# A change to a kernel

A Trainium2 kernel in raw Bass. Each change is traced through the code before it is run; then its result is given, and at the end why.

## The inputs

From the reference program:

~~~python
kernel_name = 'mk_macaron_d1_jaxref_r8_0dc3fc'
~~~

The reference program's inputs, by name, type and shape:

~~~text
L0_attn_hidden_states: float32 [16, 256, 128]
L0_attn_Wq: float32 [128, 128]
L0_attn_Wk: float32 [128, 128]
L0_attn_Wv: float32 [128, 128]
L0_attn_Wo: float32 [128, 128]
L0_ffn_gate_w: float32 [8, 128]
L0_ffn_expert_bias: float32 [8]
L0_ffn_w1: float32 [8, 128, 352]
L0_ffn_w2: float32 [8, 352, 128]
L0_ffn_w3: float32 [8, 128, 352]
~~~

## The kernel

This version passes the check below. Parts that the changes do not touch are left out, as marked.

~~~python
from contextlib import ExitStack
import concourse.bass as bass
import numpy as np
from concourse import mybir
P = 128
BATCH, SEQ, D = 16, 256, 128
HEADS, HD = 16, 8
PAIRS = HEADS // 2
EXPERTS, HIDDEN, TOP_K = 8, 352, 2
TILES = BATCH * SEQ // P
HALVES = 2
TH = TILES // HALVES
NB = BATCH // HALVES
NT = TOP_K * TH + EXPERTS - 1
NP = TOP_K * TH // 2
NS = EXPERTS - 1
NL = NP + NS
HC = -(-HIDDEN // P)
HT = HIDDEN - (HC - 1) * P
WROW = 2 * HIDDEN + HC * D
WRING = 4
# ... lines 22 to 31 stand in the diff
ROWS = 64
F32, BF16, I32 = mybir.dt.float32, mybir.dt.bfloat16, mybir.dt.int32
ALU, ACT, AX = mybir.AluOpType, mybir.ActivationFunctionType, mybir.AxisListType
C_ID, C_BEFORE, C_ONES = 0, P, 2 * P
# ... lines 36 to 39 left out
C_PART = C_SEG + EXPERTS * TH
C_TOK = C_PART + 1
C_IOTA = C_TOK + KT
C_END = C_IOTA + P
def constants():
    c = np.zeros((P, C_END), np.float32)
    c[:, C_ID:C_ID + P] = np.eye(P)
    c[:, C_BEFORE:C_BEFORE + P] = np.triu(np.ones((P, P)), 1)
    c[:, C_ONES:C_ONES + P] = 1
    c[:, C_REV:C_STEP] = EXPERTS - np.arange(EXPERTS)
    c[:, C_STEP:C_TILE] = P * np.arange(TH)
    c[:, C_TILE:C_TILE + NP] = np.arange(NP)
# ... lines 52 to 58 stand in the diff
    if value > 0:
        eng.wait_ge(sem, value)
def aside(sides, i):
    for side, ticks, settle in sides:
        advance(side, ticks, i)
        if i == settle:
            for _ in side:
                pass
def advance(side, ticks, i):
    for _ in range(ticks(i)):
        next(side, None)
def build(nc, x, xt, wq, wk, wv, wo, gate, bias, experts, consts, out):
    with ExitStack() as ctx:
        def sb(name, shape, dt=F32):
            return ctx.enter_context(nc.sbuf_tensor(name, shape, dt))
        def sem(name):
            return ctx.enter_context(nc.semaphore(name))
        X = sb("X", [P, TILES, D])
        CT = sb("CT", [P, C_END])
        WR = sb("WR", [P, WRING, WROW])
# ... lines 79 to 82 left out
        stats6 = sb("stats6", [P, TH, 6])
        mean, var, rstd, rough = ([sb(f"{n}{h}", [P, TH]) for h in range(HALVES)]
                                  for n in ("mean", "var", "rstd", "rough"))
        shift = [sb(f"shift{h}", [P, TH]) for h in range(HALVES)]
        amean, arstd = sb("amean", [P, TILES]), sb("arstd", [P, TILES])
        msum, mdiff, msq, rr = (sb(n, [P, TH]) for n in ("msum", "mdiff", "msq", "rr"))
        half_power = sb("half_power", [P, TH])
        xn = sb("xn", [P, TH, D])
# ... lines 91 to 100 left out
        coef = sb("coef", [P, TOP_K, TH])
# ... lines 102 to 108 left out
        passed = sb("passed", [P, NL, EXPERTS])
        slot_f = sb("slot_f", [P, TOP_K, TH])
        slot = [sb(f"slot{h}", [P, TOP_K, TH], I32) for h in range(HALVES)]
        expert_f = sb("expert_f", [P, NL])
        expert = [sb(f"expert{h}", [P, NL], I32) for h in range(HALVES)]
# ... lines 114 to 133 stand in the diff
        xa, xaT = sb("xa", [P, 2, D]), sb("xaT", [P, SEQ])
        split = sb("split", [P, 2, 3, SEQ], BF16)
        resid = sb("resid", [P, 2, SEQ])
        QS = [sb(f"QS{q}", [P, PAIRS, SEQ], BF16) for q in range(3)]
        KS = [sb(f"KS{q}", [P, PAIRS, SEQ], BF16) for q in range(3)]
# ... lines 139 to 144 left out
        rsum, on = sb("rsum", [P, 2, HEADS]), sb("on", [P, 2, D])
# ... lines 146 to 148 left out
        PS = [banks[:, b, :] for b in range(8)]
        s_x = [sem(f"s_x{h}") for h in range(HALVES)]
        s_const = sem("s_const")
        s_wl = [sem(f"s_wl{r}") for r in range(WRING)]
        s_half = sem("s_half")
# ... lines 154 to 168 stand in the diff
        s_st = [sem(f"s_st{r}") for r in range(RING)]
        GC = 4
        s_gath = [[sem(f"s_gath{h}_{c}") for c in range(GC)] for h in range(HALVES)]
        s_comb = sem("s_comb")
        s_out = sem("s_out")
        s_xa, s_at, s_ate, s_qk, s_v, s_ve = (sem(n) for n in ("s_xa", "s_at", "s_ate", "s_qk", "s_v", "s_ve"))
        s_hi, s_res, s_mid, s_lo = (sem(n) for n in ("s_hi", "s_res", "s_mid", "s_lo"))
        s_wr = [sem(f"s_wr{q}") for q in range(2)]
        s_stack = [[sem(f"s_stack{q}_{c}") for c in range(2)] for q in range(3)]
        s_mrow = [sem(f"s_mrow{q}") for q in range(3)]
        s_s, s_max, s_nm, s_nmt, s_nmte = (sem(n) for n in ("s_s", "s_max", "s_nm", "s_nmt", "s_nmte"))
        s_sc, s_exp2, s_av, s_ove = (sem(n) for n in ("s_sc", "s_exp2", "s_av", "s_ove"))
        s_ot, s_on, s_ont, s_onte, s_proj, s_add = (sem(n) for n in ("s_ot", "s_on", "s_ont", "s_onte",
                                                                     "s_proj", "s_add"))
        s_wa, s_vzero = sem("s_wa"), sem("s_vzero")
        chain = [0]
        def link(eng, ins):
            chain[0] += 1
            ins.then_inc(s_dve, 1)
            eng.wait_ge(s_dve, chain[0])
        block = ctx.enter_context(nc.Block())
        def norm_stats(eng, h, tiles, mean):
            for t in range(0, TH, 4):
                for i in range(t, t + 4):
# ... lines 193 to 237 stand in the diff
            eng.wait_ge(s_lge, (1, 2, 2 + NB, 2 + BATCH)[g])
            over_e = lambda a: a.unsqueeze(2).to_broadcast([P, TH, EXPERTS])
            over_t = lambda a: a.unsqueeze(1).to_broadcast([P, TH, EXPERTS])
            rev = over_t(CT[:, C_REV:C_STEP])
            link(eng, eng.tensor_tensor(shifted[:], over_e(mean[h][:, :]), over_t(gsum), ALU.mult))
            half = raw[:, EXPERTS * (1 + h * TH):EXPERTS * (1 + (h + 1) * TH)].rearrange("p (t e) -> p t e", e=EXPERTS)
            link(eng, eng.tensor_tensor(shifted[:], half, shifted[:], ALU.subtract))
            yield
            link(eng, eng.tensor_tensor(logits[:], shifted[:], over_e(rstd[h][:, :]), ALU.mult))
# ... lines 247 to 253 stand in the diff
            link(eng, eng.reciprocal(total[:], total[:]))
            yield
            link(eng, eng.tensor_tensor(score[:], weight[:], over_e(total[:, :]), ALU.mult))
            link(eng, eng.tensor_tensor(biased[:], score[:], over_t(BIAS[:, :]), ALU.add))
# ... lines 258 to 270 left out
            link(eng, eng.tensor_tensor(taken[:].rearrange("p e t -> p t e"), chosen[:, 0], chosen[:, 1],
                                        ALU.add))
            eng.tensor_reduce(rowsum[:], taken[:], AX.X, ALU.add).then_inc(s_rowsum, 1)
            yield
            for k in range(TOP_K):
# ... lines 276 to 295 stand in the diff
            et = [P, EXPERTS, TH]
            link(eng, eng.tensor_tensor(over[:], counts.unsqueeze(2).to_broadcast(et),
                                        CT[:, C_STEP:C_TILE].unsqueeze(1).to_broadcast(et), ALU.is_gt))
            link(eng, eng.tensor_reduce(tiles_of[:], over[:], AX.X, ALU.add))
# ... lines 300 to 318 left out
            eng.scalar_tensor_tensor(limit[:], pairs_of[:], 2.0 * P, before, ALU.mult, ALU.subtract)\
               .then_inc(s_lgread, 1)
            eng.wait_ge(s_lgread, 2 * g + 1)
# ... lines 322 to 336 left out
            flat_slot = slot[h][:].rearrange("p k t -> p (k t)")
            eng.tensor_scalar(tile_of[:], flat_slot, 7, None, ALU.arith_shift_right).then_inc(s_slot, 1)
            eng.tensor_scalar(pos[:], flat_slot, P - 1, None, ALU.bitwise_and).then_inc(s_slot, 1)
            eng.wait_ge(s_slot, 2 * (g + 1))
# ... lines 341 to 362 stand in the diff
                link(eng, eng.tensor_tensor(passed[:, first:last, :],
                                            CT[:, C_TILE + first:C_TILE + last].unsqueeze(2).to_broadcast(ne),
                                            end[:, :].unsqueeze(1).to_broadcast(ne), ALU.is_ge))
            yield
# ... lines 367 to 383 stand in the diff
            flat = rows[:].rearrange("p k t d -> p (k t d)")
            if h == 0:
                eng.matmul(where[:, 0:EXPERTS], ones, GATE[:], start=True, stop=True)
            for i in range(TH):
                c = EXPERTS * (i + 1 - h)
                last = eng.matmul(where[:, c:c + EXPERTS], flat[:, (h * TH + i) * P:(h * TH + i + 1) * P], GATE[:],
# ... lines 390 to 396 stand in the diff
            wait(eng, s_lgread, 2 * g)
# ... lines 398 to 459 stand in the diff
                eng.wait_ge(s_lg, 2)
                for r in range(RING):
                    eng.wait_ge(s_st[r], stored((g + 1) * NL - 1 - (((g + 1) * NL - 1 - r) % RING)))
            if n % (KT // GC) == 0:
                wait(eng, s_comb, GC * (g - 1) + n * GC // KT + 1)
            eng.indirect_dma_start(rows[:, k, t, :], None, slots_out[h],
                                   bass.IndirectOffsetOnAxis(ap=slot[h][:, k, t:t + 1], axis=0))\
               .then_inc(s_gath[h][t * GC // TH], 16)
        def combine_part(eng, g, h, c):
            per = TH // GC
            eng.wait_ge(s_gath[h][c], 16 * TOP_K * per * (g // HALVES + 1))
            a, b = (rows[:, k, c * per:(c + 1) * per, :] for k in range(TOP_K))
            xc = X[:, h * TH + c * per:h * TH + (c + 1) * per, :]
            link(eng, eng.tensor_tensor(a, a, b, ALU.add))
            eng.scalar_tensor_tensor(xc, a, 0.5, xc, ALU.mult, ALU.add).then_inc(s_comb, 1)
# ... lines 475 to 478 left out
        def expert_sync(eng, first, last):
            lag = 2
            def weights(i):
                g, l, w, row = load_of(i)
# ... lines 483 to 485 left out
                wait(eng, s_y, i - WRING + 1)
                eng.dma_start(WR[:, i % WRING, :], experts[bass.ds(e, 1), :, :].squeeze(0))\
                   .then_inc(s_wl[i % WRING], 16)
            def rows_out(i):
                g, l, w, row = load_of(i)
# ... lines 491 to 494 left out
            for i in range(first, last + lag + 2):
                if i < last:
                    weights(i)
                if i - lag - 2 >= first:
                    rows_out(i - lag - 2)
# ... lines 500 to 506 stand in the diff
                done.then_inc(s_xt, 1)
            def up(i):
                g, l, w, row = load_of(i)
                n, x, r = w * P, xeT[:, i % 2, 0:w * P], i % WRING
                eng.wait_ge(s_wl[r], 16 * (i // WRING + 1))
                eng.wait_ge(s_xte, i + 1)
                wait(eng, s_act, i - 1)
                for c in range(HC - 1):
                    done = eng.matmul(PS[2 + 2 * (i % 2)][:, c * n:(c + 1) * n], WR[:, r, c * P:(c + 1) * P], x,
                                      start=True, stop=True)
                done.then_inc(s_u1, 1)
                wait(eng, s_hidtail, i)
                for k in range(2):
                    done = eng.matmul(PS[6][0:HT, k * n:(k + 1) * n],
                                      WR[:, r, (k + 1) * HIDDEN - HT:(k + 1) * HIDDEN], x, start=True, stop=True)
                done.then_inc(s_tail, 1)
                wait(eng, s_hid, i - 1)
                for c in range(HC - 1):
                    done = eng.matmul(PS[3 + 2 * (i % 2)][:, c * n:(c + 1) * n],
                                      WR[:, r, HIDDEN + c * P:HIDDEN + (c + 1) * P], x, start=True, stop=True)
                done.then_inc(s_u3, 1)
            def down(i):
                g, l, w, row = load_of(i)
                eng.wait_ge(s_hidtail, i + 1)
                eng.wait_ge(s_hid, i + 1)
                wait(eng, s_ye, i)
                for a in range(w):
                    for c in range(HC):
                        k = P if c < HC - 1 else HT
                        done = eng.matmul(PS[1][:, a * D:(a + 1) * D],
# ... lines 537 to 539 left out
                done.then_inc(s_y, 1)
# ... lines 541 to 549 left out
        def expert_scalar(eng, first, last, *sides):
            def turned(i):
                g, l, w, row = load_of(i)
                eng.wait_ge(s_xt, i + 1)
                wait(eng, s_u3, i - 1)
                eng.copy(xeT[:, i % 2, 0:w * P], PS[0][:, 0:w * P]).then_inc(s_xte, 1)
            turned(first)
            for i in range(first, last + 1):
                if i < last:
                    g, l, w, row = load_of(i)
                    n = w * P
                    eng.wait_ge(s_u1, i + 1)
                    wait(eng, s_hid, i - 1)
# ... lines 563 to 567 left out
                if i > first:
                    g, l, w, row = load_of(i - 1)
                    r = (i - 1) % RING
                    eng.wait_ge(s_y, i)
                    wait(eng, s_st[r], stored(i - 1 - RING))
# ... lines 573 to 589 stand in the diff
                wait(eng, s_y, i - 1)
                eng.tensor_tensor(hidT[0:HT, i % 2, 2 * n:3 * n], PS[6][0:HT, n:2 * n], act1[0:HT, i % 2, 2 * n:3 * n],
                                  ALU.mult).then_inc(s_hidtail, 1)
                eng.wait_ge(s_u3, i + 1)
                eng.wait_ge(s_act, i + 1)
                eng.tensor_tensor(hidT[:, i % 2, 0:2 * n], PS[3 + 2 * (i % 2)][:, 0:2 * n], act1[:, i % 2, 0:2 * n],
                                  ALU.mult).then_inc(s_hid, 1)
                aside(sides, i)
        scale = float(HD) ** -0.5
# ... lines 599 to 601 left out
        def attention_tensor(eng, side, ticks):
            for n in range(-3, BATCH + 1):
                ahead, nxt, now, done = (0 <= n + 3 < BATCH, 0 <= n + 1 < BATCH, 0 <= n < BATCH, 0 <= n - 1 < BATCH)
                for u in range(PAIRS):
# ... lines 606 to 619 left out
                    if ahead and u == 0:
                        m = n + 3
                        eng.wait_ge(s_xa, 2 * (m + 1))
                        wait(eng, s_ve, m)
                        wait(eng, s_nmte, n + 1)
# ... lines 625 to 727 left out
        def attention_scalar(eng, side, ticks):
            for n in range(-3, BATCH + 1):
                ahead, nxt, now, done = (0 <= n + 3 < BATCH, 0 <= n + 1 < BATCH, 0 <= n < BATCH, 0 <= n - 1 < BATCH)
                for u in range(PAIRS):
                    if now:
                        wait(eng, s_av, PAIRS // 2 * n + u // 2 - 1)
                        for k in range(2):
                            f = 2 * (PAIRS * n + u) + k
                            eng.wait_ge(s_sc, f + 1)
                            eng.activation(PT[:, u % 4, 1 - k].rearrange("p t n -> p (t n)"), PS[f % 3], ACT.Exp,
                                           scale=scale).then_inc(s_exp2, 1)
# ... lines 739 to 753 left out
                    if u == 2 and ahead:
# ... lines 755 to 758 left out
                        wait(eng, s_av, PAIRS // 2 * n)
# ... lines 760 to 763 left out
                    if u == 3 and nxt:
# ... lines 765 to 767 left out
                        eng.copy(nmT[:], PS[6][0:4 * PAIRS, :].bitcast(BF16)[:, 0:SEQ]).then_inc(s_nmte, 1)
                    if u == 6 and done:
                        eng.wait_ge(s_ont, n)
                        wait(eng, s_proj, n - 1)
# ... lines 772 to 777 left out
        def raw_read(eng, m):
            eng.wait_ge(s_lg, m + 3)
            c = EXPERTS * (1 + 2 * m)
            eng.copy(raw[:, c:c + 2 * EXPERTS], PS[6][:, SEQ:SEQ + 2 * EXPERTS]).then_inc(s_lge, 1)
        def read_values(eng, n, i):
            eng.wait_ge(s_av, PAIRS // 2 * n + 2 * (i + 1))
            wait(eng, s_ot, 2 * n)
            eng.copy(oT[:, 2 * i:2 * i + 2, :].rearrange("p c n -> p (c n)"), PS[5][:, :]).then_inc(s_ove, 1)
        def normed_pair(eng, n):
            wait(eng, s_at, n)
            for i in range(2):
# ... lines 789 to 795 stand in the diff
                for u in range(PAIRS):
                    if u == 2 and ahead:
                        eng.wait_ge(s_hi, n + 4)
                        eng.tensor_tensor(resid[:], PS[6][:, :].rearrange("p (s n) -> p s n", s=2),
                                          split[:, :, 0, :], ALU.subtract).then_inc(s_res, 1)
                    todo = maxima_of(n, u)
                    if todo is not None:
                        m, pair = todo
                        for e in range(2):
                            f = 2 * (PAIRS * m + pair) + e
                            eng.wait_ge(s_s, f + 1)
                            if pair == 0 and e == 0:
                                wait(eng, s_nm, m)
                            eng.tensor_reduce(mx[:, :, e, pair], PS[3 + e][:, :].rearrange("p (q n) -> p q n", q=2),
                                              AX.X, ALU.max).then_inc(s_max, 1)
                    if u == 2 and ahead:
                        eng.wait_ge(s_mid, n + 4)
                        eng.tensor_tensor(split[:, :, 2, :], resid[:], split[:, :, 1, :], ALU.subtract).then_inc(s_lo, 1)
                    if u == 2 and nxt:
                        eng.wait_ge(s_max, 2 * PAIRS * (n + 2))
                        wait(eng, s_nmt, n + 1)
# ... lines 817 to 819 left out
                        eng.scalar_tensor_tensor(n4[:, :, 1, :], m4, -1.0, n4[:, :, 0, :], ALU.mult,
                                                 ALU.subtract).then_inc(s_nm, 1)
                    if u in (4, 5) and done:
                        qt = u - 4
                        eng.wait_ge(s_ot, 2 * n - 1 + qt)
                        sums = PS[6][:, :].rearrange("p (a c) -> p a c", c=32)
                        link(eng, eng.reciprocal(rsum[:, qt, :], sums[:, :, HD]))
                        wait(eng, s_ont, n - 1)
                        eng.tensor_tensor(on[:, qt, :].rearrange("p (a d) -> p a d", d=HD), sums[:, :, 0:HD],
                                          rsum[:, qt, :].unsqueeze(2).to_broadcast([P, HEADS, HD]),
                                          ALU.mult).then_inc(s_on, 1)
                    if u == 6 and 0 <= n + 4 < BATCH:
                        normed_pair(eng, n + 4)
                    if u == 7 and done:
                        eng.wait_ge(s_proj, n)
# ... lines 835 to 841 stand in the diff
                    stack(eng, n + 2, 0)
                    stack(eng, n + 2, 1)
                if 0 <= n + 1 < BATCH:
                    m = n + 1
                    eng.wait_ge(s_nmte, m + 1)
                    for t in range(2):
                        eng.dma_start(QS[m % 3][STACK + t:STACK + t + ROWS + 1:ROWS],
                                      nmT[2 * PAIRS * t:2 * PAIRS * (t + 1), :]).then_inc(s_mrow[m % 3], 16)
                if n + 3 < BATCH:
# ... lines 851 to 856 left out
                    for s, reps in ((0, 2), (1, 3)):
                        parts = 6 // reps
                        eng.dma_start(flat[s, :, 0:6, :].rearrange("c (a b) n -> c a (b n)", a=reps),
                                      split[:, s, 0:parts, :].rearrange("c b n -> c (b n)").unsqueeze(1)
                                      .to_broadcast([P, reps, parts * SEQ])).then_inc(s_wr[w], 16)
                    eng.dma_start(flat[0, :, 6, :], split[:, 0, 0, :]).then_inc(s_wr[w], 16)
                    eng.dma_start(flat[1, :, 6, :], split[:, 1, 2, :]).then_inc(s_wr[w], 16)
        def stack(eng, m, c):
            q, w = m % 3, m % 2
            eng.wait_ge(s_wr[w], 64 * (m // 2 + 1))
            wait(eng, s_sc, 2 * (PAIRS * (m - 3) + 4 * (c + 1)))
            pairs = slice(4 * c, 4 * c + 4)
            for e in range(2):
                for side, dst in ((0, QS[q]), (1, KS[q])):
# ... lines 871 to 876 stand in the diff
            sp.dma_start(X[:, 0:TH, :], xv[:, 0:TH, :]).then_inc(s_x[0], 16)
            sp.dma_start(CT[:], consts).then_inc(s_const, 16)
            turned_x = rows[:].rearrange("p k t d -> p (k t d)")
# ... lines 880 to 882 left out
            sp.dma_start(BIAS[:], bias.partition_broadcast(P)).then_inc(s_const, 16)
            sp.dma_start(X[:, TH:TILES, :], xv[:, TH:TILES, :]).then_inc(s_x[1], 16)
# ... lines 885 to 891 left out
            for h in range(HALVES):
                for c in range(GC):
                    tiles = slice(h * TH + c * TH // GC, h * TH + (c + 1) * TH // GC)
                    sp.wait_ge(s_comb, GC * (HALVES + h) + c + 1)
                    sp.dma_start(ov[:, tiles, :], X[:, tiles, :]).then_inc(s_out, 16)
            sp.wait_ge(s_out, 16 * HALVES * GC)
        @block.gpsimd
        def _(pool):
            pool.memset(half_power[:], -0.5).then_inc(s_half, 1)
# ... lines 901 to 906 left out
            for q in range(4):
                pool.memset(V1[q][:, :, :, HD:32], 0.0).then_inc(s_vzero, 1)
            pool.wait_ge(s_vzero, 10)
# ... lines 910 to 954 stand in the diff
            act.copy(raw[:, 0:EXPERTS * (TH + 1)], PS[7][:, 0:EXPERTS * (TH + 1)]).then_inc(s_lge, 1)
            act.wait_ge(s_lg, 2)
            act.copy(raw[:, EXPERTS * (TH + 1):], PS[0][:, 0:EXPERTS * TH]).then_inc(s_lge, 1)
# ... lines 958 to 964 stand in the diff
            for _ in side:
                pass
            expert_scalar(act, HALVES * NL, 2 * HALVES * NL, (route_scalar(act, 3), early(2), 3 * NL - 2))
        @block.tensor
        def _(pe):
# ... lines 970 to 972 left out
            for _ in route_tensor(pe, 0):
                pass
            pe.wait_ge(s_lge, 2)
            expert_tensor(pe, 0, HALVES * NL, (route_tensor(pe, 1), early(0), NL - 2))
# ... lines 977 to 983 stand in the diff
            for _ in side:
                pass
            pe.wait_ge(s_exp2, 2 * PAIRS * BATCH)
            pe.wait_ge(s_ove, 2 * BATCH)
            pe.wait_ge(s_add, BATCH)
            pe.wait_ge(s_lge, BATCH + 2)
            expert_tensor(pe, HALVES * NL, 2 * HALVES * NL, (route_tensor(pe, 3), early(2), 3 * NL - 2))
        @block.vector
# ... lines 992 to 1021 stand in the diff
                pass
def chained(*programs):
    for p in programs:
        yield from p
def kernel(L0_attn_hidden_states, L0_attn_Wq, L0_attn_Wk, L0_attn_Wv, L0_attn_Wo, L0_ffn_gate_w,
# ... lines 1027 to 1034 left out
    def by_expert(w1, w2, w3):
# ... lines 1036 to 1039 left out
        for c in range(HC):
            part = w2[:, c * P:(c + 1) * P, :]
# ... lines 1042 to 1058 left out
~~~

## The check

Each version is built for the chip and then run in the instruction-level simulator with its race detector on. The run must end, and the outputs must be finite and agree with the reference within bounds. A version can fail by a data race, a semaphore race, a deadlock, NaN or inf, wrong values, a read of memory that it has not written, or a refusal by the build. The simulator fills memory that was never written with NaN and refuses most reads of bytes that still belong to an earlier tile. The race detector takes semaphore waits and drains, with what follows from them, as order. Queue order serves between TensorE's matmuls and transposes, except in the row-tile case below; on another engine it does not order a compute instruction's write after an earlier compute instruction's read, whatever the distance. It also counts as data races, when nothing orders them, two engines on one PSUM bank and 32-partition quadrant, reads included; two matmuls from different row tiles of one tiling mode into one bank and quadrant; and two Pool instructions in which different Q7 cores both read or both write the same 16 partitions, the cores being counted from each operand's start partition. A wait on an engine's compute instruction covers its earlier compute instructions. Most reads of SBUF or PSUM bytes last written under another tensor's name are refused, padding included.

## Change 1, to the kernel above

~~~diff
--- before.py
+++ after.py
@@ -22,10 +22,10 @@
 LN_EPS = 1e-5
 FAR = 1e30
 TWO_ONES = float(np.uint32(0x3F803F80).view(np.float32))
-SIDE = PAIRS * (NB + 1 - 2)
 RG = TH // 4
 RING = 4
-XR = 12
+XR = 16
+LEAD = 5
 KT = TOP_K * TH
 NTERM = 7
 STACK = HD * NTERM
@@ -52,7 +52,7 @@
     c[:, C_TILE + NP:C_SEG] = np.arange(NS)
     c[:, C_SEG:C_PART] = np.tile(np.arange(TH) > 0, EXPERTS)
     c[:, C_PART] = np.arange(P)
-    c[:, C_TOK:C_IOTA] = np.tile(P * (1 + np.arange(TH)), TOP_K)
+    c[:, C_TOK:C_IOTA] = P * (1 + np.arange(KT))
     c[:, C_IOTA:C_END] = np.arange(P)
     return c
 def wait(eng, sem, value):
@@ -114,20 +114,20 @@
         rows = sb("rows", [P, TOP_K, TH, D])
         pos, tile_of = sb("pos", [P, KT], I32), sb("tile_of", [P, KT], I32)
         posb, tileb = sb("posb", [P, KT], BF16), sb("tileb", [P, KT], BF16)
-        partb, rest = sb("partb", [P, 3, KT], BF16), sb("rest", [P, KT])
-        iota = sb("iota", [P, P], BF16)
-        hot = sb("hot", [P, KT, P], BF16)
-        there = sb("there", [P, KT, NT], BF16)
-        brow = sb("brow", [P, 5, KT, NT], BF16)
-        id_f, sum_f = sb("id_f", [P, NT]), sb("sum_f", [P, NT])
+        factor, offset = sb("factor", [P, TOP_K, TH]), sb("offset", [P, TOP_K, TH])
+        tokb = sb("tokb", [P, KT], BF16)
+        count = sb("count", [P, P, KT], BF16)
+        hot = sb("hot", [P, P, KT], BF16)
+        there = sb("there", [P, NT, KT], BF16)
+        brow = sb("brow", [P, 2, NT, KT], BF16)
+        id_f = sb("id_f", [P, NT])
         idx = [sb(f"idx{h}", [P, NT], I32) for h in range(HALVES)]
-        sc = [sb(f"sc{h}", [P, NT]) for h in range(HALVES)]
         xe = sb("xe", [P, XR, 2, D])
         xeT = sb("xeT", [P, 2, 2 * P])
         act1 = sb("act1", [P, 2, HC * 2 * P])
         hidT = sb("hidT", [P, 2, HC * 2 * P])
         ye = sb("ye", [P, RING, 2, D])
-        normed_rows = [nc.dram_tensor(f"normed_rows{h}", [TH * P, D], F32).ap() for h in range(HALVES)]
+        routed_rows = [nc.dram_tensor(f"routed_rows{h}", [TOP_K * TH * P, D], F32).ap() for h in range(HALVES)]
         slots_out = [nc.dram_tensor(f"slots_out{h}", [NT * P, D], F32).ap() for h in range(HALVES)]
         WQ, WK, WV, WO = (sb(n, [P, D]) for n in ("WQ", "WK", "WV", "WO"))
         identb = sb("identb", [P, P], BF16)
@@ -154,15 +154,15 @@
         s_dve = sem("s_dve")
         s_var, s_pow = sem("s_var"), sem("s_pow")
         s_xr, s_rt, s_rte, s_lg = sem("s_xr"), sem("s_rt"), sem("s_rte"), sem("s_lg")
-        s_lge, s_rstd = sem("s_lge"), sem("s_rstd")
+        s_lge = sem("s_lge")
         s_xtr = [sem(f"s_xtr{h}") for h in range(HALVES)]
         s_shift, s_exp = sem("s_shift"), sem("s_exp")
         s_rowsum, s_count = sem("s_rowsum"), sem("s_count")
         s_slot, s_expert, s_lgread = sem("s_slot"), sem("s_expert"), sem("s_lgread")
-        s_xn = [sem(f"s_xn{h}") for h in range(HALVES)]
+        s_coef = sem("s_coef")
+        s_xn = [sem(f"s_xn{c}") for c in range(RG)]
         s_hot, s_inv, s_idx = sem("s_hot"), sem("s_inv"), sem("s_idx")
         s_xe = [sem(f"s_xe{r}") for r in range(XR)]
-        s_scaled = sem("s_scaled")
         s_xt, s_xte, s_u1, s_tail, s_u3 = sem("s_xt"), sem("s_xte"), sem("s_u1"), sem("s_tail"), sem("s_u3")
         s_act, s_acttail, s_hid, s_hidtail = sem("s_act"), sem("s_acttail"), sem("s_hid"), sem("s_hidtail")
         s_y, s_ye = sem("s_y"), sem("s_ye")
@@ -193,45 +193,44 @@
                     chain[0] += 1
                     eng.bn_stats(stats6[:, i, :], tiles[:, i, :]).then_inc(s_dve, 1)
                 yield
-            yield from norm_sums(eng, h, mean)
-        def norm_sums(eng, h, mean):
+            yield from norm_sums(eng, h, slice(0, TH), mean)
+        def norm_sums(eng, h, t, mean):
             eng.wait_ge(s_dve, chain[0])
-            link(eng, eng.tensor_tensor(msum[:], stats6[:, :, 1], stats6[:, :, 4], ALU.add))
-            link(eng, eng.tensor_tensor(mdiff[:], stats6[:, :, 1], stats6[:, :, 4], ALU.subtract))
-            link(eng, eng.tensor_tensor(var[h][:], stats6[:, :, 2], stats6[:, :, 5], ALU.add))
-            yield
-            link(eng, eng.tensor_scalar(mean, msum[:], 0.5, None, ALU.mult))
-            link(eng, eng.scalar_tensor_tensor(msq[:], mdiff[:], 0.25, mdiff[:], ALU.mult, ALU.mult))
-            link(eng, eng.tensor_scalar(var[h][:], var[h][:], 1.0 / D, LN_EPS, ALU.mult, ALU.add))
-            eng.tensor_tensor(var[h][:], var[h][:], msq[:], ALU.add).then_inc(s_var, 1)
-            yield
-        def norm_root(eng, n, h, rstd, done=None):
+            link(eng, eng.tensor_tensor(msum[:, t], stats6[:, t, 1], stats6[:, t, 4], ALU.add))
+            link(eng, eng.tensor_tensor(mdiff[:, t], stats6[:, t, 1], stats6[:, t, 4], ALU.subtract))
+            link(eng, eng.tensor_tensor(var[h][:, t], stats6[:, t, 2], stats6[:, t, 5], ALU.add))
+            yield
+            link(eng, eng.tensor_scalar(mean, msum[:, t], 0.5, None, ALU.mult))
+            link(eng, eng.scalar_tensor_tensor(msq[:, t], mdiff[:, t], 0.25, mdiff[:, t], ALU.mult, ALU.mult))
+            link(eng, eng.tensor_scalar(var[h][:, t], var[h][:, t], 1.0 / D, LN_EPS, ALU.mult, ALU.add))
+            eng.tensor_tensor(var[h][:, t], var[h][:, t], msq[:, t], ALU.add).then_inc(s_var, 1)
+            yield
+        def norm_root(eng, n, h, t, rstd):
             yield
             eng.wait_ge(s_pow, n + 1)
-            link(eng, eng.tensor_tensor(rr[:], rough[h][:], rough[h][:], ALU.mult))
-            link(eng, eng.scalar_tensor_tensor(rr[:], rr[:], -0.5, var[h][:], ALU.mult, ALU.mult))
-            last = eng.scalar_tensor_tensor(rstd, rr[:], 1.5, rough[h][:], ALU.add, ALU.mult)
-            if done is None:
-                link(eng, last)
-            else:
-                last.then_inc(done, 1)
-                eng.wait_ge(done, (0, 1, 4, 5).index(n) + 1)
-            yield
-        def finish_half(eng, g, h, n):
-            for c in range(GC):
-                combine_part(eng, g, h, c)
-                yield
-                for i in range(c * TH // GC, (c + 1) * TH // GC):
-                    eng.wait_ge(s_comb, GC * g + c + 1)
+            link(eng, eng.tensor_tensor(rr[:, t], rough[h][:, t], rough[h][:, t], ALU.mult))
+            link(eng, eng.scalar_tensor_tensor(rr[:, t], rr[:, t], -0.5, var[h][:, t], ALU.mult, ALU.mult))
+            link(eng, eng.scalar_tensor_tensor(rstd, rr[:, t], 1.5, rough[h][:, t], ALU.add, ALU.mult))
+            yield
+        def finish_group(eng, q):
+            h, per = q // 2, TH // GC
+            for c in range(q % 2 * 2, q % 2 * 2 + 2):
+                combine_part(eng, h, h, c)
+                yield
+                for i in range(c * per, (c + 1) * per):
+                    eng.wait_ge(s_comb, GC * h + c + 1)
                     chain[0] += 1
                     eng.bn_stats(stats6[:, i, :], X[:, h * TH + i, :]).then_inc(s_dve, 1)
                 yield
-            tiles = slice(h * TH, (h + 1) * TH)
-            yield from norm_sums(eng, h, amean[:, tiles])
-            yield from norm_root(eng, n, h, arstd[:, tiles])
+            t = group(q)
+            tiles = slice(h * TH + t.start, h * TH + t.stop)
+            yield from norm_sums(eng, h, t, amean[:, tiles])
+            yield from norm_root(eng, 2 + q, h, t, arstd[:, tiles])
+        def group(q):
+            return slice(q % 2 * TH // 2, (q % 2 + 1) * TH // 2)
         def route_norm(eng, n, h):
             yield from norm_stats(eng, h, X[:, h * TH:(h + 1) * TH, :], mean[h][:])
-            yield from norm_root(eng, n, h, rstd[h][:], s_rstd)
+            yield from norm_root(eng, n, h, slice(0, TH), rstd[h][:])
             link(eng, eng.scalar_tensor_tensor(shift[h][:], mean[h][:], -1.0, rstd[h][:], ALU.mult, ALU.mult))
         def route_vector(eng, g, h):
             xh = X[:, h * TH:(h + 1) * TH, :]
@@ -247,7 +246,7 @@
             link(eng, eng.tensor_reduce(colmax[:], logits[:], AX.X, ALU.max))
             yield
             eng.tensor_tensor(shifted[:], logits[:], over_e(colmax[:, :]), ALU.subtract).then_inc(s_shift, 1)
-            for _ in range(10):
+            for _ in range(12):
                 yield
             eng.wait_ge(s_exp, g + 1)
             link(eng, eng.tensor_reduce(total[:], weight[:], AX.X, ALU.add))
@@ -276,20 +275,17 @@
                 link(eng, eng.tensor_tensor(picked[:, k], chosen[:, k], score[:], ALU.mult))
             yield
             link(eng, eng.tensor_reduce(coef[:], picked[:], AX.X, ALU.add))
+            over_k = lambda a: a[h][:].unsqueeze(1).to_broadcast([P, TOP_K, TH])
+            wait(eng, s_xr, KT * g)
+            eng.tensor_tensor(factor[:], coef[:], over_k(rstd), ALU.mult).then_inc(s_coef, 1)
+            eng.tensor_tensor(offset[:], coef[:], over_k(shift), ALU.mult).then_inc(s_coef, 1)
             yield
             flat = lambda a: a[:].rearrange("p e t -> p (e t)")
             link(eng, eng.tensor_tensor_scan(flat(upto), CT[:, C_SEG:C_PART], flat(taken), 0.0,
                                              ALU.mult, ALU.add))
             link(eng, eng.tensor_tensor(place[:], upto[:], taken[:], ALU.subtract))
             yield
-            flat_coef = coef[:].rearrange("p k t -> p (k t)")
-            link(eng, eng.tensor_copy(partb[:, 0], flat_coef))
-            link(eng, eng.tensor_tensor(rest[:], flat_coef, partb[:, 0], ALU.subtract))
-            link(eng, eng.tensor_copy(partb[:, 1], rest[:]))
-            yield
-            link(eng, eng.tensor_tensor(rest[:], rest[:], partb[:, 1], ALU.subtract))
-            link(eng, eng.tensor_copy(partb[:, 2], rest[:]))
-            for _ in range(7):
+            for _ in range(12):
                 yield
             eng.wait_ge(s_count, g + 1)
             before, counts = PS[7][:, 0:EXPERTS], PS[7][:, EXPERTS:2 * EXPERTS]
@@ -341,22 +337,17 @@
             link(eng, eng.tensor_copy(tileb[:], tile_of[:]))
             link(eng, eng.tensor_copy(posb[:], pos[:]))
             yield
-            link(eng, eng.tensor_tensor(there[:], tileb[:].unsqueeze(2).to_broadcast([P, KT, NT]),
-                                        iota[:, 0:NT].unsqueeze(1).to_broadcast([P, KT, NT]), ALU.is_equal))
-            yield
-            eng.tensor_tensor(brow[:, 0], there[:], CT[:, C_TOK:C_IOTA].unsqueeze(2).to_broadcast([P, KT, NT]),
-                              ALU.mult).then_inc(s_hot, 1)
+            nk = [P, NT, KT]
+            link(eng, eng.tensor_tensor(there[:], tileb[:].unsqueeze(1).to_broadcast(nk), count[:, 0:NT, :],
+                                        ALU.is_equal))
+            yield
+            eng.tensor_tensor(brow[:, 0], there[:], tokb[:].unsqueeze(1).to_broadcast(nk), ALU.mult).then_inc(s_hot, 1)
             eng.tensor_scalar(brow[:, 1], there[:], CT[:, C_PART:C_PART + 1], None, ALU.mult).then_inc(s_hot, 1)
             yield
-            for v in range(3):
-                eng.tensor_tensor(brow[:, 2 + v], there[:], partb[:, v].unsqueeze(2).to_broadcast([P, KT, NT]),
-                                  ALU.mult).then_inc(s_hot, 1)
-                yield
-            for c in range(4):
-                part = slice(c * KT // 4, (c + 1) * KT // 4)
-                shape = [P, KT // 4, P]
-                eng.tensor_tensor(hot[:, part, :], iota[:].unsqueeze(1).to_broadcast(shape),
-                                  posb[:, part].unsqueeze(2).to_broadcast(shape), ALU.is_equal).then_inc(s_hot, 1)
+            for c in range(2):
+                part = slice(c * P // 2, (c + 1) * P // 2)
+                eng.tensor_tensor(hot[:, part, :], posb[:].unsqueeze(1).to_broadcast([P, P // 2, KT]),
+                                  count[:, part, :], ALU.is_equal).then_inc(s_hot, 1)
                 yield
             for first, last, end in ((0, NP, last_pair), (NP, NL, last_single)):
                 ne = [P, last - first, EXPERTS]
@@ -367,17 +358,14 @@
             link(eng, eng.tensor_reduce(expert_f[:], passed[:], AX.X, ALU.add))
             link(eng, eng.tensor_scalar(expert_f[:], expert_f[:], float(EXPERTS - 1), None, ALU.min))
             eng.tensor_copy(expert[h][:], expert_f[:]).then_inc(s_expert, 1)
-            for _ in range(7):
+            for _ in range(18):
                 yield
             eng.wait_ge(s_inv, g + 1)
             ids = PS[7][:, 0:2 * NT].rearrange("p (v j) -> p j v", v=2)
-            link(eng, eng.tensor_reduce(id_f[:], ids, AX.X, ALU.add))
+            eng.tensor_reduce(id_f[:], ids, AX.X, ALU.add).then_inc(s_lgread, 1)
+            eng.wait_ge(s_lgread, 2 * (g + 1))
             link(eng, eng.tensor_scalar(id_f[:], id_f[:], -float(P), 0.0, ALU.add, ALU.max))
             eng.tensor_copy(idx[h][:], id_f[:]).then_inc(s_idx, 1)
-            yield
-            sums = PS[7][:, 2 * NT:5 * NT].rearrange("p (v j) -> p j v", v=3)
-            eng.tensor_reduce(sc[h][:], sums, AX.X, ALU.add).then_inc(s_lgread, 1)
-            eng.wait_ge(s_lgread, 2 * (g + 1))
             yield
         def raw_logits(eng, h, where):
             eng.wait_ge(s_xtr[h], 16)
@@ -390,7 +378,7 @@
                                   start=True, stop=True)
             last.then_inc(s_lg, 1)
         def route_tensor(eng, g):
-            for _ in range(36):
+            for _ in range(38):
                 yield
             eng.wait_ge(s_rowsum, g + 1)
             wait(eng, s_lge, min(g + 1, 2))
@@ -398,62 +386,68 @@
             eng.matmul(PS[7][:, 0:EXPERTS], CT[:, C_BEFORE:C_BEFORE + P], rowsum[:], start=True, stop=True)
             eng.matmul(PS[7][:, EXPERTS:2 * EXPERTS], ones, rowsum[:], start=True, stop=True)\
                .then_inc(s_count, 1)
-            for _ in range(24):
+            for _ in range(32):
                 yield
             eng.wait_ge(s_lgread, 2 * g + 1)
-            for c in range(4):
-                eng.wait_ge(s_hot, 9 * g + 6 + c)
-                for i in range(c * KT // 4, (c + 1) * KT // 4):
-                    last = eng.matmul(PS[7][:, 0:5 * NT], hot[:, i, :], brow[:, :, i, :],
-                                      start=i == 0, stop=i == KT - 1)
-                if c == 3:
+            eng.wait_ge(s_hot, 4 * (g + 1))
+            for i in range(KT):
+                last = eng.matmul(PS[7][:, 0:2 * NT].rearrange("p (v j) -> p v j", v=2), hot[:, :, i], brow[:, :, :, i],
+                                  start=i == 0, stop=i == KT - 1)
+                if i == KT - 1:
                     last.then_inc(s_inv, 1)
-                yield
+                if i % 8 == 7:
+                    yield
         def route_scalar(eng, g):
             for _ in range(16):
                 yield
             eng.wait_ge(s_shift, g + 1)
             eng.activation(weight[:], shifted[:], ACT.Exp).then_inc(s_exp, 1)
-            yield
+            for _ in range(22):
+                yield
             h = g % HALVES
-            if g:
-                eng.wait_ge(s_xn[(g - 1) % HALVES], 16 * RG * ((g - 1) // HALVES + 1))
-            for i in range(TH):
-                eng.activation(xn[:, i, :], X[:, h * TH + i, :], ACT.Identity, bias=shift[h][:, i:i + 1],
-                               scale=rstd[h][:, i:i + 1]).then_inc(s_xr, 1)
-                if i % 4 == 3:
-                    eng.wait_ge(s_xr, TH * g + i + 1)
-                    eng.dma_start(normed_rows[h].rearrange("(t p) d -> p t d", p=P)[:, i - 3:i + 1, :],
-                                  xn[:, i - 3:i + 1, :]).then_inc(s_xn[h], 16)
-                if i % 2 == 1:
-                    yield
-        def root_gpsimd(eng, n):
+            eng.wait_ge(s_coef, 2 * (g + 1))
+            for i in range(KT):
+                k, t = i // TH, i % TH
+                if t % 4 == 0:
+                    wait(eng, s_xn[t // 4], 16 * (TOP_K * g + k))
+                eng.activation(xn[:, t, :], X[:, h * TH + t, :], ACT.Identity, bias=offset[:, k, t:t + 1],
+                               scale=factor[:, k, t:t + 1]).then_inc(s_xr, 1)
+                if t % 4 == 3:
+                    eng.wait_ge(s_xr, KT * g + i + 1)
+                    eng.dma_start(routed_rows[h].rearrange("(t p) d -> p t d", p=P)[:, i - 3:i + 1, :],
+                                  xn[:, t - 3:t + 1, :]).then_inc(s_xn[t // 4], 16)
+                yield
+        def root_gpsimd(eng, n, h, t=slice(0, TH)):
             eng.wait_ge(s_var, n + 1)
-            eng.tensor_tensor(rough[n % 2][:], var[n % 2][:], half_power[:], ALU.pow).then_inc(s_pow, 1)
+            eng.tensor_tensor(rough[h][:, t], var[h][:, t], half_power[:, t], ALU.pow).then_inc(s_pow, 1)
         def load_of(i):
             g, j = i // NL, i % NL
             if j % 3 == 2:
                 return g, NP + j // 3, 1, (2 * NP + j // 3) * P
             l = j - (j + 1) // 3
             return g, l, 2, 2 * l * P
-        def tiles_until(i):
-            return sum(load_of(k)[2] for k in range(i + 1))
         def landed(i):
             return 16 * sum(load_of(k)[2] for k in range(i % XR, i + 1, XR))
         def stored(i):
             return 16 * sum(load_of(k)[2] for k in range(i % RING, i + 1, RING))
-        def gather_in(eng, g, j):
-            i, h = g * NL + j, g % HALVES
-            _, l, w, row = load_of(i)
-            if j == 0:
-                eng.wait_ge(s_idx, g + 1)
-                eng.wait_ge(s_xn[h], 16 * RG * (g // HALVES + 1))
-            wait(eng, s_xt, i - XR + 1)
-            for a in range(w):
-                tile = row // P + a
-                eng.indirect_dma_start(xe[:, i % XR, a, :], None, normed_rows[h],
-                                       bass.IndirectOffsetOnAxis(ap=idx[h][:, tile:tile + 1], axis=0))\
-                   .then_inc(s_xe[i % XR], 16)
+        def gathers_in(eng, g):
+            h = g % HALVES
+            eng.wait_ge(s_idx, g + 1)
+            for c in range(RG):
+                eng.wait_ge(s_xn[c], 16 * TOP_K * (g + 1))
+            for i in range(g * NL, (g + 1) * NL):
+                _, l, w, row = load_of(i)
+                wait(eng, s_xt, i - XR + 1)
+                for a in range(w):
+                    tile = row // P + a
+                    eng.indirect_dma_start(xe[:, i % XR, a, :], None, routed_rows[h],
+                                           bass.IndirectOffsetOnAxis(ap=idx[h][:, tile:tile + 1], axis=0))\
+                       .then_inc(s_xe[i % XR], 16)
+                    yield
+        def gathers_out(eng, g):
+            for n in range(KT):
+                gather_out(eng, g, n)
+                yield
         def gather_out(eng, g, n):
             h, t, k = g % HALVES, n // TOP_K, n % TOP_K
             if n == 0:
@@ -500,7 +494,7 @@
         def expert_tensor(eng, first, last, *sides):
             def turn(i):
                 g, l, w, row = load_of(i)
-                eng.wait_ge(s_scaled, tiles_until(i))
+                eng.wait_ge(s_xe[i % XR], landed(i))
                 wait(eng, s_xte, i)
                 for a in range(w):
                     done = eng.transpose(PS[0][:, a * P:(a + 1) * P], xe[:, i % XR, a, :], ident)
@@ -573,17 +567,7 @@
                     eng.copy(ye[:, r, 0:w, :].rearrange("p a d -> p (a d)"), PS[1][:, 0:w * D]).then_inc(s_ye, 1)
                 aside(sides, i)
         def expert_vector(eng, first, last, *sides):
-            def scaled(i):
-                g, l, w, row = load_of(i)
-                eng.wait_ge(s_xe[i % XR], landed(i))
-                for a in range(w):
-                    x, tile = xe[:, i % XR, a, :], row // P + a
-                    eng.tensor_scalar(x, x, sc[g % HALVES][:, tile:tile + 1], None, ALU.mult).then_inc(s_scaled, 1)
-            scaled(first)
-            scaled(first + 1)
             for i in range(first, last):
-                if i + 2 < last:
-                    scaled(i + 2)
                 g, l, w, row = load_of(i)
                 n = w * P
                 eng.wait_ge(s_acttail, i + 1)
@@ -789,7 +773,7 @@
                 t = 2 * n + i
                 eng.tensor_scalar(xa[:, i, :], X[:, t, :], amean[:, t:t + 1], arstd[:, t:t + 1],
                                   ALU.subtract, ALU.mult).then_inc(s_xa, 1)
-        def attention_vector(eng, side, ticks):
+        def attention_vector(eng, *sides):
             normed_pair(eng, 0)
             for n in range(-3, BATCH + 1):
                 ahead, nxt, now, done = (0 <= n + 3 < BATCH, 0 <= n + 1 < BATCH, 0 <= n < BATCH, 0 <= n - 1 < BATCH)
@@ -835,7 +819,7 @@
                         xb = X[:, 2 * n - 2:2 * n, :]
                         eng.tensor_tensor(xb, PS[6][:, 0:SEQ].rearrange("p (q n) -> p q n", q=2), xb,
                                           ALU.add).then_inc(s_add, 1)
-                    advance(side, ticks, PAIRS * n + u)
+                    aside(sides, PAIRS * n + u)
         def attention_sync(eng):
             for n in range(-3, BATCH):
                 if 0 <= n + 2 < BATCH:
@@ -871,6 +855,51 @@
                     eng.dma_start(dst[ROWS * e:ROWS * e + STACK, pairs, :],
                                   scratch[w, side, e, pairs].rearrange("r d t n -> (d t) r n"))\
                        .then_inc(s_stack[q][c], 16)
+        def expert_gpsimd(eng, g, ins):
+            first = g * NL
+            ins = chained(ins, gathers_in(eng, g + 1))
+            outs = gathers_out(eng, g)
+            if g == 0:
+                for _ in range(8):
+                    next(ins)
+            wanted = KT // 2 if g == 0 else KT
+            for i in range(first, first + 2 * NL):
+                wait(eng, s_xt, i + 1)
+                j = i - first
+                if j == 2:
+                    root_gpsimd(eng, (1, 7)[g // 2], 1)
+                next(ins, None)
+                if j < NL + 3 or i % 2 == 0 or wanted == 0:
+                    next(ins, None)
+                if j >= NL + 3:
+                    for _ in range(1 + (g > 0) * (i % 2)):
+                        if wanted:
+                            next(outs)
+                            wanted -= 1
+            for _ in ins:
+                pass
+            if g == 0:
+                root_gpsimd(eng, 2, 0, group(0))
+                for n in range(KT // 2, KT):
+                    c = n * GC // KT
+                    wait(eng, s_gath[0][c], 16 * (n % (KT // GC) - 1))
+                    next(outs)
+                root_gpsimd(eng, 3, 0, group(1))
+            else:
+                for _ in outs:
+                    pass
+                for _ in gathers_out(eng, g + 1):
+                    pass
+        def none(i):
+            return 0
+        def early(g):
+            return lambda i: 5 if g * NL <= i < (g + 1) * NL else 0
+        def late(g, *loads):
+            return lambda i: 2 * int(i - g * NL in loads)
+        def in_attention(i):
+            return 2 * int(i >= PAIRS * (NB + 1))
+        def from_step(first):
+            return lambda i: int(i >= first)
         @block.sync
         def _(sp):
             xv = x.rearrange("(t p) d -> p t d", p=P)
@@ -910,45 +939,20 @@
             for q in range(4):
                 pool.memset(V1[q][:, :, :, HD:HD + 1], 1.0).then_inc(s_vzero, 1)
             pool.wait_ge(s_vzero, 14)
-            root_gpsimd(pool, 0)
-            for g in (0, 2):
-                for j in range(NL):
-                    gather_in(pool, g, j)
-                    if g == 0 and j == 5:
-                        root_gpsimd(pool, 1)
-                    if g == 2 and j == XR - 1:
-                        root_gpsimd(pool, 5)
-                for j in range(XR + 2):
-                    gather_in(pool, g + 1, j)
-                n = 0
-                for j in range(XR + 2, NL):
-                    for _ in range(4):
-                        if n < KT:
-                            gather_out(pool, g, n)
-                            n += 1
-                    gather_in(pool, g + 1, j)
-                for n in range(n, KT):
-                    gather_out(pool, g, n)
-                if g == 0:
-                    root_gpsimd(pool, 2)
-                for n in range(KT):
-                    gather_out(pool, g + 1, n)
-                if g == 0:
-                    root_gpsimd(pool, 3)
-                    root_gpsimd(pool, 4)
-        def none(i):
-            return 0
-        def early(g):
-            return lambda i: 4 if g * NL <= i < (g + 1) * NL else 0
-        def late(g):
-            return lambda i: 2 * int(i - g * NL in (9, 13, 17, 21))
-        def in_attention(i):
-            if i < PAIRS * (NB + 1):
-                return int(i >= 2 * PAIRS)
-            return 2 if i >= 0 else 0
-        def idle(ticks):
-            for _ in range(ticks):
-                yield
+            root_gpsimd(pool, 0, 0)
+            expert_gpsimd(pool, 0, gathers_in(pool, 0))
+            outs = gathers_out(pool, 1)
+            for n in range(KT):
+                wait(pool, s_exp2, PAIRS * (n // (KT // 2)) * PAIRS + 2 * (n % (KT // 2)))
+                next(outs)
+                if n % (KT // 2) == KT // 2 - 1:
+                    root_gpsimd(pool, 4 + n // (KT // 2), 1, group(2 + n // (KT // 2)))
+            root_gpsimd(pool, 6, 0)
+            ins = gathers_in(pool, 2)
+            for n in range(2 * LEAD):
+                pool.wait_ge(s_exp2, min(2 * PAIRS * BATCH, 2 * PAIRS * (BATCH - 1) + 2 * n))
+                next(ins)
+            expert_gpsimd(pool, 2, ins)
         @block.scalar
         def _(act):
             act.wait_ge(s_lg, 1)
@@ -958,7 +962,7 @@
             for _ in route_scalar(act, 0):
                 pass
             expert_scalar(act, 0, HALVES * NL, (route_scalar(act, 1), early(0), NL - 2))
-            side = chained(idle(SIDE), route_scalar(act, 2))
+            side = route_scalar(act, 2)
             attention_scalar(act, side, in_attention)
             raw_turned(act, BATCH - 1)
             raw_read(act, BATCH - 1)
@@ -977,7 +981,7 @@
             pe.wait_ge(s_wa, 64)
             pe.wait_ge(s_vzero, 14)
             pe.wait_ge(s_ye, HALVES * NL)
-            side = chained(idle(SIDE), route_tensor(pe, 2))
+            side = route_tensor(pe, 2)
             attention_tensor(pe, side, in_attention)
             turn_raw(pe, BATCH - 1)
             gate_raw(pe, BATCH - 1)
@@ -992,30 +996,32 @@
         def _(dve):
             dve.wait_ge(s_const, 48)
             link(dve, dve.tensor_copy(identb[:], ident))
-            link(dve, dve.tensor_copy(iota[:], CT[:, C_IOTA:C_END]))
+            link(dve, dve.tensor_copy(tokb[:], CT[:, C_TOK:C_IOTA]))
+            link(dve, dve.tensor_copy(count[:], CT[:, C_IOTA:C_END].unsqueeze(2).to_broadcast([P, P, KT])))
             dve.wait_ge(s_x[0], 16)
             for _ in route_norm(dve, 0, 0):
                 pass
             for _ in route_vector(dve, 0, 0):
                 pass
             dve.wait_ge(s_x[1], 16)
-            done = finish_half(dve, 0, 0, 2)
+            done = finish_group(dve, 0)
             expert_vector(dve, 0, HALVES * NL,
                           (chained(route_norm(dve, 1, 1), route_vector(dve, 1, 1)), early(0), NL - 2),
-                          (done, late(1), -1))
+                          (done, late(1, 15, 21, 22), -1))
             for _ in done:
                 pass
-            side = chained(finish_half(dve, 1, 1, 3),
-                           idle(SIDE - 2 * GC - 4), route_norm(dve, 4, 0),
-                           route_vector(dve, 2, 0))
-            attention_vector(dve, side, in_attention)
+            side = chained(route_norm(dve, 6, 0), route_vector(dve, 2, 0))
+            attention_vector(dve, (finish_group(dve, 1), from_step(-4), PAIRS),
+                             (finish_group(dve, 2), from_step(2 * PAIRS + 7), -9),
+                             (finish_group(dve, 3), from_step(6 * PAIRS + 7), -9),
+                             (side, in_attention, -9))
             for _ in side:
                 pass
             dve.wait_ge(s_add, BATCH)
             done = combine(dve, 2, 0)
             expert_vector(dve, HALVES * NL, 2 * HALVES * NL,
-                          (chained(route_norm(dve, 5, 1), route_vector(dve, 3, 1)), early(2), 3 * NL - 2),
-                          (done, late(3), -1))
+                          (chained(route_norm(dve, 7, 1), route_vector(dve, 3, 1)), early(2), 3 * NL - 2),
+                          (done, late(3, 12, 17, 22), -1))
             for _ in done:
                 pass
             for _ in combine(dve, 3, 1):
~~~

### Trace

1. Hunks, in order.
 - Constants: SIDE goes, XR becomes 16, LEAD is 5, C_TOK becomes P*(1+arange(KT)).
 - Buffers: partb, rest, iota, sum_f and sc go. factor, offset, tokb and count arrive. hot, there and brow get KT innermost. normed_rows becomes routed_rows with 4096 rows.
 - Semaphores: s_rstd and s_scaled go, s_coef arrives, s_xn becomes one per chunk.
 - Norms: slices `t`, finish_group for four quarters, roots numbered 0 to 7.
 - route_vector: factor/offset, s_hot 4 per route, 12/12/18 idle yields, PS[7] columns 0 to 77.
 - route_tensor and route_scalar: 38 and 32 yields, 32 activations with a DMA per four tiles.
 - Gathers: gathers_in and gathers_out become generators; turn waits on s_xe directly; `scaled` goes.
 - attention_vector takes several sides; expert_gpsimd is new; the Pool, Scalar, Tensor and Vector programs are re-threaded.

2. Sizes. xe +4096, count +8192, brow -7488, partb/rest/iota/sum_f/sc -1044, factor/offset/tokb +320: net +4076 bytes per partition. Much of the rest is left out, so no total can be formed.

3. Is the row index exact? tokb holds 128*(1+i), i up to 31, each exact in bf16, as is the partition up to 127. After -128 the id is 128*i + p, and the ACT DMA writes routed_rows at tile i = k*16+t. Empty slots clamp to row 0. The coefficient used to multiply xe and now multiplies xn through `factor` and `offset`, so the product is the same. The index is sound.

4. Are hot, brow and there reused safely? PE waits `s_hot, 4 * (g + 1)`; increments are 1+1+2 = 4. DVE waits `s_inv, g + 1` before the next route, which covers the matmul reads and, through s_hot, the DVE reads. tokb and count are written by linked copies before route 0. The matmul output is 78 fp32 columns in one bank, and id_f reads it after s_inv. That closes.

5. factor/offset: DVE waits `s_xr, KT * g` before overwriting; ACT waits `s_coef, 2 * (g + 1)`. xn chunk t//4 is rewritten after `wait(eng, s_xn[t // 4], 16 * (TOP_K * g + k))`, so only one DMA is in flight per s_xn. gathers_in waits 32*(g+1) on all four. Sound.

6. xe ring. Load i waits s_xt >= i-15, which is turn(i-16). turn waits `landed(i)`, the full sum for its slot, and the next occupant is not issued before that turn. Sound.

7. Root order. DVE emits s_var for route 0, route 1, groups 0 to 3, route 2, route 3. Pool runs n = 0, 1, 2, 3, 4, 5, 6, 7 with matching halves and slices. Group 1 starts at step -4 and its eighth tick is at step 3, before normed_pair(4) at step 6. Group 2 finishes near 30 (needed at 38), group 3 near 62 (needed at 70). Those close.

8. Pool, expert_gpsimd(0). Eight gathers, then two per load: 40 by j = 15, where the 40th waits for route 1. All 39 gathers of route 0 are out by then, so loads up to 22 can run. root 1 at j = 2 needs s_xt >= 3; DVE blocks on it in aside(1) after finishing load 1, which does not hold up turn(2). The first gather out waits for stores of loads up to 22, independent of Pool. No deadlock shown here.

9. Pool, after that loop: `wait(pool, s_gath[0][c], 16 * (n % (KT // GC) - 1))`, n = 16 to 31, c = n // 8. For n = 16 the value is -16 and for n = 17 it is 0, so `wait` issues nothing. Earlier passes over s_gath[0][2] do not exist (g = 0), so it starts at 0. Gathers 16 and 17 are both issued with `.then_inc(s_gath[h][t * GC // TH], 16)`; t = 8 for both, so both go to s_gath[0][2]. At n = 18 the wait is >= 16 with both in flight.

10. Can different increments meet that wait? The Trainium skill on DMA says that the sixteen SDMA engines each add one as their share lands, that two DMAs in flight on one semaphore can fill a count before the earlier has landed, and that completion is not FIFO for an issuing engine. So 16 may come from a mix of gathers 16 and 17. The same occurs at n = 19 (>= 32 with three issued) up to n = 23, and again for c = 3. The wait protects no bytes, only pace: combine_part waits for the full 128, so values are not at risk. It is nevertheless a wait that different increments can meet, and no other line orders gather 17 behind 16: s_comb at n = 16 is 16*4//32 - 4 + 1 = -1, skipped.

11. Do other printed new waits share this? s_xe and s_gath in combine_part are full sums; s_xn has one DMA in flight; the s_exp2 throttles count ACT instructions in order. Only step 9 has a partial DMA count.

12. Second half. expert_gpsimd(2) issues outs from j = 26: one at even i, two at odd i, giving 15 by i = 81, 24 by i = 87, and 30 at i = 91; the last two follow the loop, after s_xt >= 92. DVE advances `combine(dve, 2, 0)` two ticks at i = 81, 86 and 91. Lines 475 to 478 hold combine and are left out. If it yields once per part, part 3 is reached at i = 86 and needs all 32 outs. Pool needs turn(91) for the later ones, while up(88) waits for s_hidtail >= 88, which DVE cannot give from aside(86): a hang. If two ticks go to a part, parts 0 to 2 land at 81, 86, 91 with 8, 16 and 24 outs needed, and it closes. The unseen lines decide, so this is only a possible fault.

13. Late route 2. gathers_in(2) starts at s_exp2 >= 240 and is capped by `min(2 * PAIRS * BATCH, ...)` = 256, the full count. The Pool has nothing more to give attention after root 6, so no cycle forms.

14. Weighing. The partial wait on s_gath[0][2] comes first in time, at the end of the first expert phase, and is visible on every schedule: two gathers in flight feed a wait for one gather's count. The possible hang of step 12 would be met much later. The forecast is a semaphore race at the Pool's throttle; the hang is the second candidate.

Verdict before the run: it fails with a semaphore race (chance of passing: 17 in 100).

### Result

The version failed with a semaphore race.

~~~text
SemaphoreRace: Pool (I-2463) waits for semaphore $166 s_gath0_2 >= 16, which can be met by Pool (I-2457) (incremented it to 16) and also by Pool (I-2460) (incremented it to 32): on hardware the wait may pass after either.
~~~

## Trying a fix

Steps 9 and 10 found this fault. The message's Pool wait I-2463, `s_gath0_2` >= 16, is the throttle at n = 18, with gathers 16 and 17 (I-2457, I-2460) in flight. Each wait must count every gather already issued on its semaphore; the same expression serves c = 3.

~~~diff
--- before.py
+++ after.py
@@ -883,5 +883,5 @@
                 for n in range(KT // 2, KT):
                     c = n * GC // KT
-                    wait(eng, s_gath[0][c], 16 * (n % (KT // GC) - 1))
+                    wait(eng, s_gath[0][c], 16 * (n % (KT // GC)))
                     next(outs)
                 root_gpsimd(eng, 3, 0, group(1))
~~~

At n = 17 the wait is for 16 with only gather 16 issued, and so on to 112 at n = 23; each next gather is issued after a full count, so no other increment can meet it. The same holds for chunk 3. These waits need only DMAs already issued, hence no new cycle. The main remaining risk is step 12: if the unseen `combine` yields once per part, load 86 asks for all 32 gathers and the second expert phase hangs. Chance of passing: 62 in 100.

The patched version deadlocked.

~~~text
DeadlockException: Deadlock detected!
simulate(): machine quiescent with 50 timeline(s) still parked — deadlock:
  core 0 I-11492: parked on SemWait { wait: SyncWait { sync_type: semaphore, id: 168, ant_name: Some("s_gath1_0"), wait_mode: sem_ge_imm, wait_value: Some(128), wait_reg: None }, receive_overhead_ns: 7 }
  core 0 I-11494: parked on DeviceAcquire { device: Engine { engine: DVE, component: WAIT_STAGE }, role: OTHER, parts: DeviceParts { mask: 65535, mode: 0 } }
  core 0 I-11496: parked on DeviceAcquire { device: Engine { engine: DVE, component: WAIT_STAGE }, role: OTHER, parts: DeviceParts { mask: 65535, mode: 0 } }
  core 0 I-11498: parked on DeviceAcquire { device: Engine { engine: DVE, component: WAIT_STAGE }, role: OTHER, parts: DeviceParts { mask: 65535, mode: 0 } }
[cut]
~~~

### A second try, on top of the first

The semaphore race is gone; a fault that it hid now shows in the cut message. I-11492 waits for `s_gath1_0` >= 128, which is `combine_part` of `finish_group(dve, 2)`, chunk 0: 16 * 2 * 4. `attention_vector` counts steps from PAIRS * -3 = -24, so the settle value -9, meant never to match, matches at n = -2, u = 7 and drains groups 2 and 3 and the route. Group 1 starts only at -4, so Pool's `root_gpsimd(pool, 3, ...)` still waits for s_var >= 4 and gathers_out(1) never starts. Step 7 missed this. The settle must lie below -24; -4 * PAIRS does. Step 12's hang is mended too: the unseen `combine` likely yields once per part, so load 86 would need gathers that wait for turn 91.

~~~diff
--- before.py
+++ after.py
@@ -1013,7 +1013,7 @@
             side = chained(route_norm(dve, 6, 0), route_vector(dve, 2, 0))
             attention_vector(dve, (finish_group(dve, 1), from_step(-4), PAIRS),
-                             (finish_group(dve, 2), from_step(2 * PAIRS + 7), -9),
-                             (finish_group(dve, 3), from_step(6 * PAIRS + 7), -9),
-                             (side, in_attention, -9))
+                             (finish_group(dve, 2), from_step(2 * PAIRS + 7), -4 * PAIRS),
+                             (finish_group(dve, 3), from_step(6 * PAIRS + 7), -4 * PAIRS),
+                             (side, in_attention, -4 * PAIRS))
             for _ in side:
                 pass
@@ -1022,5 +1022,5 @@
             expert_vector(dve, HALVES * NL, 2 * HALVES * NL,
                           (chained(route_norm(dve, 7, 1), route_vector(dve, 3, 1)), early(2), 3 * NL - 2),
-                          (done, late(3, 12, 17, 22), -1))
+                          (done, late(3, 12, 22), -1))
             for _ in done:
                 pass
~~~

Groups 1, 2 and 3 now run at steps -4 to 3, 23 to 30 and 55 to 62, before the pairs at 6, 38 and 70 and in Pool's root order. With one yield per part, load 81 needs 16 gathers, given by turn 82, and load 91 needs 32, given after turn 91; with two yields it needs fewer. Later combines hold up Pool's last gathers and SP's stores of `out`. The risk is a further fault in route 2 or the second expert phase, neither reached yet. Chance of passing: 66 in 100.

The patched version passed the check.

The run confirms that both faults are gone (not run on a chip). The race is cured at the cost of overlap: one gather of a chunk is in flight, not two. At n = 24 the target is 0, so "each next gather is issued after a full count" fails there, harmlessly. "The settle must lie below -24" is too strict: a value above 135 would never match either. "Step 12's hang is mended" guesses at the left-out `combine`; no run tested `late(3, 12, 22)` alone, and it gives up the ticks at load 86.

## Why change 1 failed

The rule that decides the race is in the message: a wait must not be one that different increments can meet. The Trainium skill's DMA page supports it, since the increments of two DMAs in flight on one semaphore can mix. An increment that the wait did not count is safe when it is ordered after the wait, or after the increments counted; here gather 17 was ordered after neither. Before the change these gathers went out with no such throttle, so no partial count existed.

The second fault has its own rule: a settle value drains its side at whatever step equals it, so a value meant never to match must lie outside the loop's range. In `attention_vector` that range is -24 to 135, and -9 is in it. The earlier code called `advance` there, which has no settle.

On a chip this wait alone harms no data. The gathers fill separate rows, and `combine_part` waits for the full 16 * 2 * 4 = 128. It only sets the pace, so only the checker objects.

The trace in hindsight. Steps 9 and 10 decided the first result, and their counts hold.

Step 7 is false: "Group 2 finishes near 30". With the settle at -9 the side is drained there, before group 1 starts. Its "groups 0 to 3" order of s_var fails with it, as does "group 3 near 62", and step 13 overlooks that route 2 has the same settle. The deadlock after the first try confirms that hang; with the settle moved, the patched version passed.

Step 12 rested on the left-out `combine`. Its counts 15, 24 and 30 hold. The patched version has no ticks at load 86, so its pass leaves the doubt open. Step 8's turn(2) claim rests partly on left-out lines.

To carry over. When a wait on a DMA semaphore is used as a throttle, count the DMAs in flight on it: a partial count is ambiguous when an increment that it leaves out is ordered neither after the wait nor after the increments that it counts. When a generator gets a settle step, check whether the value lies within the loop's range, ends included, since the whole side is drained at the step that equals it.
